# Macaron block: ternary feed-forward halves around rotary block-causal multi-head attention

A Trainium2 kernel in raw Bass, and a series of changes to it. Each change is traced through the code, then its result is given.

For each of two batches the kernel runs a layer-normalised ternary feed-forward half step, 16-head attention with rotary embedding, and a second feed-forward half step, with all engine streams written by hand. The attention part is a software pipeline of `LAST_STEP` steps: projections of a group of four heads go into PSUM bank `pp`, are rotated through `t1` and `rot`, split into two float16 parts in `rhl`, and moved by sync through the DRAM buffer `spread` into one of three `qst`/`kst` sets. One group later a first score product gives row maxima, which are transposed through `pp` into `mrows` and moved into `qst`; another group later a second score product feeds the exponentials `probs`, their sums in `psum` and the context in `acc`. The helpers `proj_after`, `max_head`, `b_unit` and `ctx_half` place each stage at a fixed lag in its engine's program. Counting semaphores, raised by the producing instruction or transfer, are what order the engines.

## The inputs

The reference program's inputs, by name, type and shape:

~~~text
L0_attn_x: float32 [2, 1024, 512]
L0_attn_w_q: float32 [512, 512]
L0_attn_w_k: float32 [512, 512]
L0_attn_w_v: float32 [512, 512]
L0_attn_w_o: float32 [512, 512]
L0_ffn_weight: float32 [512, 512]
L0_ffn_bias: float32 [512]
L0_ffn_ln_gamma: float32 [512]
L0_ffn_ln_beta: float32 [512]
~~~

## The kernel

This version passes the check below.

~~~python
from contextlib import ExitStack
import concourse.bass as bass
from concourse import mybir
F32 = mybir.dt.float32
F16 = mybir.dt.float16
ALU = mybir.AluOpType
ACT = mybir.ActivationFunctionType
AX = mybir.AxisListType
BATCH, T, C, HEADS = 2, 1024, 512, 16
D = C // HEADS
P = 128
TILES = T // P
CC = C // P
HALF = 512
BLOCKS = T // HALF
GH = P // D
GROUPS = HEADS // GH
SETS = 3
LN_EPS = 1e-5
Q_EPS = 1e-5
W_SCALE = 64.0
QK_SCALE = 16.0
CTX_SCALE = 16.0
EXP_SCALE = float(D) ** -0.5 / (QK_SCALE * QK_SCALE)
MAX_SCALE = 2048.0
MASK_ROW = 3 * D
MAX_ROW = MASK_ROW + TILES
ROWS_A = MAX_ROW
ROWS_B = MAX_ROW + 2
STEPS = 48
A_START, B_START = 6, 16
SUM_LAG, PV_LAG = 6, 8
P_PLACES = 3
A_ORDER = [(i, half) for i in range(TILES) for half in range(i // 4 + 1)]
A_UNITS = len(A_ORDER)
B_ORDER = [(half, j) for half in range(BLOCKS) for j in range(4 * half + 4)]
LAST_STEP = STEPS * (GROUPS + 2) + B_START + PV_LAG + 2
O_START = STEPS * (GROUPS + 1) + B_START + 28
DVE_LINKS = 3 * TILES + 2 * HEADS
def macaron(nc, x, w_q, w_k, w_v, w_o, w_f, bias, gamma, beta, cos_t, sin_t, ident_in, ident16_in,
            q_rows, k_rows, spread, out):
    ctx = ExitStack()
    with ctx:
        def sb(name, shape, dt):
            return ctx.enter_context(nc.sbuf_tensor(name, shape, dt))
        def sem(name):
            return ctx.enter_context(nc.semaphore(name))
        xs = sb("xs", [P, TILES, C], F32)
        xh = sb("xh", [P, CC, T], F16)
        xl = sb("xl", [P, CC, T], F16)
        vs = sb("vs", [P, TILES, C], F32)
        ch = sb("ch", [P, GROUPS, T], F16)
        cl = sb("cl", [P, GROUPS, T], F16)
        wh = sb("wh", [P, 4, CC, C], F16)
        wl = sb("wl", [P, 4, CC, C], F16)
        wt = sb("wt", [P, CC, C], F16)
        cos_s = sb("cos_s", [P, T], F32)
        sin_s = sb("sin_s", [P, T], F32)
        qst = sb("qst", [P, SETS, GH, T], F16)
        kst = sb("kst", [P, SETS, GH, T], F16)
        rhl = sb("rhl", [P, 2, 2, HALF], F16)
        t1 = sb("t1", [P, 2, HALF], F32)
        big = sb("big", [P, 32 * 256], F32)
        y = big[:, 0:4096].rearrange("p (b t c) -> p b t c", b=2, t=4)
        f = big[:, 4096:8192].rearrange("p (b c n) -> p b c n", b=BLOCKS, c=CC)
        probs = big[:, 0:6144].rearrange("p (s h n) -> p s h n", s=P_PLACES, h=GH)
        rot = big[:, 6144:7168].rearrange("p (s n) -> p s n", s=2)
        rec = big[:, 7168:7680]
        cf = big[:, 7680:8192]
        fh, fl = xh, xl
        stage = [xs[:, 4:8, :],
                 qst[:, 0, :, :].rearrange("p h t -> p (h t)").bitcast(F32).rearrange("p (a b) -> p a b", a=4),
                 ch[:, :, :].rearrange("p g t -> p (g t)").bitcast(F32).rearrange("p (a b) -> p a b", a=4),
                 cl[:, :, :].rearrange("p g t -> p (g t)").bitcast(F32).rearrange("p (a b) -> p a b", a=4)]
        wf_s = xs[:, 0:4, :]
        wtg = xl[:, 0:2, :].rearrange("p a t -> p (a t)").rearrange("p (a b) -> p a b", a=4)
        biasb = sb("biasb", [P, C], F32)
        ident = sb("ident", [P, P], F32)
        ident16 = sb("ident16", [P, P], F16)
        ones = sb("ones", [P, P], F32)
        gam = sb("gam", [P, CC], F32)
        bet = sb("bet", [P, CC], F32)
        sums = sb("sums", [P, 4], F32)
        stats = sb("stats", [P, TILES, 6], F32)
        mv = sb("mv", [P, TILES, 2], F32)
        var_e = sb("var_e", [P, TILES], F32)
        half_neg = sb("half_neg", [P, TILES], F32)
        rstd = sb("rstd", [P, TILES], F32)
        rmax = sb("rmax", [P, HEADS * A_UNITS], F32)
        mparts = sb("mparts", [P, 2, 2, TILES], F16)
        mrows = sb("mrows", [2 * TILES, 2, P], F16)
        hold = sb("hold", [P, 6], F32)
        bank = [ctx.enter_context(nc.psum_tensor(f"bank{i}", [P, HALF], F32)) for i in range(8)]
        pa = bank[0:3]
        pb = bank[3:5]
        acc = bank[5]
        psum = bank[6]
        pp = bank[7]
        tr = [t[:, :] for t in bank[0:4]]
        pf = [bank[4], bank[6]]
        pv = [bank[5], bank[6]]
        pw = [bank[7], bank[2]] * 2 + [bank[7], bank[5]] * 2
        s_const = sem("s_const")
        s_bias = sem("s_bias")
        s_w = [sem(f"s_w{i}") for i in range(5)]
        s_rows = sem("s_rows")
        s_pool0 = sem("s_pool0")
        s_abs = sem("s_abs")
        s_tot = sem("s_tot")
        s_tern = sem("s_tern")
        s_wh = sem("s_wh")
        s_wl = sem("s_wl")
        s_x = [sem(f"s_x{i}") for i in range(BLOCKS)]
        s_link = sem("s_link")
        s_aggr = sem("s_aggr")
        s_var = sem("s_var")
        s_rstd = sem("s_rstd")
        s_y = sem("s_y")
        s_xb = sem("s_xb")
        s_ytr = sem("s_ytr")
        s_f = sem("s_f")
        s_fl = sem("s_fl")
        s_ffn = sem("s_ffn")
        s_xup = sem("s_xup")
        s_xtr = sem("s_xtr")
        s_xh = sem("s_xh")
        s_xl = sem("s_xl")
        s_v = sem("s_v")
        s_vs = sem("s_vs")
        s_proj = sem("s_proj")
        s_rot = sem("s_rot")
        s_spread = [sem(f"s_spread{i}") for i in range(2)]
        s_rope = sem("s_rope")
        s_rh = sem("s_rh")
        s_rl = sem("s_rl")
        s_stack = [sem(f"s_stack{i}") for i in range(4)]
        s_qa = sem("s_qa")
        s_max = sem("s_max")
        s_mp = sem("s_mp")
        s_mtr = sem("s_mtr")
        s_mrows = sem("s_mrows")
        s_mdma = [sem(f"s_mdma{i}") for i in range(GH)]
        s_qb = sem("s_qb")
        s_eb = sem("s_eb")
        s_sum = sem("s_sum")
        s_pv = sem("s_pv")
        s_ln = sem("s_ln")
        s_rec = sem("s_rec")
        s_cf = sem("s_cf")
        s_ch = sem("s_ch")
        s_cl = sem("s_cl")
        s_o = sem("s_o")
        s_oup = sem("s_oup")
        s_out = sem("s_out")
        STORED = 16 * TILES
        block = ctx.enter_context(nc.Block())
        def proj_unit(k, lag=0):
            g, r = divmod(k - lag, STEPS)
            if 0 <= g < GROUPS and r % A_UNITS < 6:
                return g, r // A_UNITS, r % A_UNITS
        def proj_after(k, lag):
            u = proj_unit(k, lag)
            return u[:2] if u and u[2] == 5 else None
        def v_unit(k, lag=0):
            g, r = divmod(k - lag, STEPS)
            if 0 <= g < BLOCKS and r % A_UNITS >= 6:
                return 4 * g + r // A_UNITS, r % A_UNITS - 6
        def o_unit(k, lag=0):
            r, i = divmod(k - lag - O_START, 6)
            if 0 <= r < 4:
                return r, i
        def a_unit(k):
            g, r = divmod(k - A_START, STEPS)
            if 1 <= g <= GROUPS:
                return g - 1, r // A_UNITS, *A_ORDER[r % A_UNITS]
        def max_head(k, lag):
            t = a_unit(k - lag)
            return t[:2] if t and t[2:] == A_ORDER[-1] else None
        def b_unit(k):
            g, r = divmod(k - B_START, STEPS)
            if 2 <= g < GROUPS + 2:
                half, j = B_ORDER[r // GH]
                q0 = max(half * HALF, j * P)
                return g - 2, r // GH, r % GH, half, j, q0, (half + 1) * HALF - q0
        def pv_step(k, lag):
            t = b_unit(k - lag)
            return (t[0], t[1], *t[3:]) if t and t[2] == 0 else None
        def ctx_half(k, lag=1):
            s = pv_step(k - lag, PV_LAG)
            return (s[0], s[2]) if s and s[3] == 4 * s[2] + 3 else None
        @block.sync
        def _(sp):
            sp.dma_start(wf_s, w_f.rearrange("(a p) o -> p a o", p=P)).then_inc(s_w[4], 16)
            sp.sem_inc(s_o, 1)
            sp.sem_inc(s_out, 16)
            with sp.Fori(0, BATCH) as b:
                sp.wait_ge(s_o, b * TILES + 1)
                for bl in range(BLOCKS):
                    sp.dma_start(vs[:, 4 * bl:4 * bl + 4, :],
                                 x[bass.ds(b, 1), bl * HALF:(bl + 1) * HALF, :].rearrange("b (t p) c -> p (b t) c", p=P)
                                 ).then_inc(s_x[bl], 16)
                for k in range(LAST_STEP):
                    if u := proj_after(k, 6):
                        g, m = u
                        n = 4 * g + m
                        sp.wait_ge(s_rl, b * 16 + n + 1)
                        if n >= 2:
                            g2, m2 = divmod(n - 2, 4)
                            sp.wait_ge(s_stack[m2], (b * GROUPS + g2 + 1) * 16)
                        low, again = (slice(0, 3, 2), 1) if m % 2 else (slice(0, 2), 2)
                        sp.dma_start(spread[n % 2, low].rearrange("a p t -> p a t"), rhl[:, n % 2, :, :]
                                     ).then_inc(s_spread[n % 2], 16)
                        sp.dma_start(spread[n % 2, again], rhl[:, n % 2, 0, :]).then_inc(s_spread[n % 2], 16)
                    if u := proj_after(k, 9):
                        g, m = u
                        n = 4 * g + m
                        dst, cols = (kst if m % 2 else qst), slice(m // 2 * HALF, (m // 2 + 1) * HALF)
                        sp.wait_ge(s_spread[n % 2], (b * 8 + n // 2 + 1) * 32)
                        if g >= SETS:
                            sp.wait_ge(s_qb, b * STEPS * GROUPS + STEPS * (g - SETS + 1))
                        sp.dma_start(dst[0:MASK_ROW, g % SETS, :, cols],
                                     spread[n % 2].rearrange("a (d h) t -> (a d) h t", h=GH)).then_inc(s_stack[m], 16)
                    if e := max_head(k, 6):
                        g, h = e
                        n = GH * g + h
                        sp.wait_ge(s_mrows, b * 16 + n + 1)
                        sp.dma_start(qst[MAX_ROW:ROWS_B, g % SETS, h, :], mrows[:, n % 2, :]).then_inc(s_mdma[h], 16)
        @block.gpsimd
        def _(pool):
            pool.memset(ones[:, :], 1.0).then_inc(s_pool0, 1)
            pool.memset(half_neg[:, :], -0.5).then_inc(s_pool0, 1)
            pool.wait_ge(s_pool0, 2)
            pool.wait_ge(s_bias, 16)
            pool.tensor_scalar(biasb[:, :], biasb[:, :], 0.5, None, ALU.mult).then_inc(s_pool0, 1)
            pool.wait_ge(s_pool0, 3)
            with pool.Fori(0, BATCH) as b:
                def rstd_of(bl, i):
                    cols = slice(4 * bl, 4 * bl + 4)
                    pool.wait_ge(s_var, b * 6 + i + 1)
                    pool.tensor_tensor(rstd[:, cols], var_e[:, cols], half_neg[:, cols], ALU.pow).then_inc(s_rstd, 1)
                def add_bias(bl, n, rows):
                    pool.wait_ge(s_y, b * 24 + n)
                    for r in range(4 * bl, 4 * bl + 4):
                        pool.tensor_tensor(xs[:, r, :], rows[:, r, :], biasb[:, :], ALU.add).then_inc(s_xb, 1)
                rstd_of(0, 0)
                rstd_of(1, 1)
                pool.wait_ge(s_out, b * STORED + 16)
                add_bias(0, 4, vs)
                add_bias(1, 8, vs)
                rstd_of(0, 2)
                rstd_of(1, 3)
                for k in range(LAST_STEP):
                    if u := proj_after(k, 2):
                        n = 4 * u[0] + u[1]
                        pool.wait_ge(s_rot, b * 16 + n + 1)
                        pool.tensor_tensor(t1[:, n % 2, :], t1[:, n % 2, :], rot[:, n % 2, :], ALU.add).then_inc(s_rope, 1)
                    if u := proj_after(k, 5):
                        n = 4 * u[0] + u[1]
                        pool.wait_ge(s_rh, b * 16 + n + 1)
                        pool.tensor_tensor(rhl[:, n % 2, 1, :], t1[:, n % 2, :], rhl[:, n % 2, 0, :], ALU.subtract
                                           ).then_inc(s_rl, 1)
                    if c := ctx_half(k, 5):
                        g, half = c
                        cols = slice(half * HALF, (half + 1) * HALF)
                        pool.wait_ge(s_ch, b * 8 + 2 * g + half + 1)
                        pool.tensor_tensor(cl[:, g, cols], cf, ch[:, g, cols], ALU.subtract).then_inc(s_cl, 1)
                for bl in range(BLOCKS):
                    rstd_of(bl, 4 + bl)
                    add_bias(bl, 20 + 4 * bl, xs)
                pool.wait_ge(s_xup, b * 16 + 16)
        @block.scalar
        def _(act):
            nc.scalar.preload_act_table_set("natural_log_exp_and_others")
            for i, w in enumerate((w_q, w_k, w_v, w_o)):
                act.dma_start(stage[i], w.rearrange("(a p) o -> p a o", p=P)).then_inc(s_w[i], 16)
            act.dma_start(biasb[:, :], bias.broadcast_to([P, C])).then_inc(s_bias, 16)
            act.dma_start(ident[:, :], ident_in).then_inc(s_const, 16)
            act.dma_start(ident16[:, :], ident16_in).then_inc(s_const, 16)
            act.dma_start(gam[:, :], gamma).then_inc(s_const, 16)
            act.dma_start(bet[:, :], beta).then_inc(s_const, 16)
            act.dma_start(cos_s[:, :], cos_t).then_inc(s_const, 16)
            act.dma_start(sin_s[:, :], sin_t).then_inc(s_const, 16)
            for i in range(4):
                act.wait_ge(s_w[i], 16)
                nc.scalar.activation(wh[:, i, :, :], stage[i], ACT.Copy, scale=W_SCALE).then_inc(s_wh, 1)
            act.wait_ge(s_wl, 2)
            for stack, first, last, rows in ((qst, MASK_ROW, MAX_ROW, q_rows), (kst, MASK_ROW, ROWS_B, k_rows)):
                act.dma_start(stack[first:last, :, :, :].rearrange("r s h t -> r (s h) t"),
                              rows.rearrange("r (a t) -> r a t", a=1).broadcast_to([last - first, SETS * GH, T])
                              ).then_inc(s_rows, 16)
            with act.Fori(0, BATCH) as b:
                def scale_shift(n_t):
                    bl = n_t // CC % 2
                    cols = slice(bl * HALF, (bl + 1) * HALF)
                    for cc in range(CC):
                        act.wait_ge(s_ytr, b * 16 + n_t + cc + 1)
                        nc.scalar.activation(fh[:, cc, cols], tr[cc], ACT.Identity, bias=bet[:, cc:cc + 1],
                                             scale=gam[:, cc:cc + 1])
                        nc.scalar.activation(f[:, bl, cc, :], tr[cc], ACT.Identity, bias=bet[:, cc:cc + 1],
                                             scale=gam[:, cc:cc + 1]).then_inc(s_f, 1)
                def x_high(bl):
                    for cc in range(CC):
                        act.wait_ge(s_xtr, b * 8 + CC * bl + cc + 1)
                        nc.scalar.activation(xh[:, cc, bl * HALF:(bl + 1) * HALF], tr[cc], ACT.Copy).then_inc(s_xh, 1)
                act.wait_ge(s_const, 16 * 6)
                scale_shift(0)
                scale_shift(CC)
                x_high(0)
                x_high(1)
                for k in range(LAST_STEP):
                    if (v := v_unit(k, 1)) and v[1] == 5:
                        r = v[0]
                        act.wait_ge(s_v, b * TILES + r + 1)
                        nc.scalar.activation(vs[:, r, :], pv[r % 2][:, :], ACT.Copy, scale=1.0 / W_SCALE).then_inc(s_vs, 1)
                    if t := b_unit(k):
                        g, st, h, half, j, q0, n = t
                        u = STEPS * g + GH * st + h
                        act.wait_ge(s_qb, b * 192 + u + 1)
                        if 12 * g + st >= P_PLACES:
                            act.wait_ge(s_pv, b * 48 + 12 * g + st + 1 - P_PLACES)
                        nc.scalar.activation(probs[:, st % P_PLACES, h, 0:n], pb[u % 2][:, 0:n], ACT.Exp,
                                             scale=EXP_SCALE).then_inc(s_eb, 1)
                    if u := proj_after(k, 4):
                        n = 4 * u[0] + u[1]
                        act.wait_ge(s_rope, b * 16 + n + 1)
                        if n >= 2:
                            act.wait_ge(s_spread[n % 2], (b * 8 + n // 2) * 32)
                        nc.scalar.activation(rhl[:, n % 2, 0, :], t1[:, n % 2, :], ACT.Copy).then_inc(s_rh, 1)
                    if c := ctx_half(k, 0):
                        n = 2 * c[0] + c[1]
                        act.wait_ge(s_sum, b * 48 + 12 * c[0] + 4 + 8 * c[1])
                        if n:
                            act.wait_ge(s_cf, b * 8 + n)
                        nc.scalar.activation(rec, psum[:, :], ACT.Ln).then_inc(s_ln, 1)
                        act.wait_ge(s_ln, b * 8 + n + 1)
                        nc.scalar.activation(rec, rec, ACT.Exp, scale=-1.0).then_inc(s_rec, 1)
                    if c := ctx_half(k, 4):
                        g, half = c
                        act.wait_ge(s_cf, b * 8 + 2 * g + half + 1)
                        nc.scalar.activation(ch[:, g, half * HALF:(half + 1) * HALF], cf, ACT.Copy).then_inc(s_ch, 1)
                scale_shift(2 * CC)
                scale_shift(3 * CC)
                for r in range(TILES):
                    act.wait_ge(s_xup, b * 16 + TILES + r + 1)
                    act.dma_start(out[bass.ds(b, 1), r * P:(r + 1) * P, :].rearrange("b p c -> p (b c)"), xs[:, r, :]).then_inc(s_out, 16)
            act.wait_ge(s_out, BATCH * STORED + 16)
        @block.vector
        def _(dve):
            dve.wait_ge(s_w[4], 16)
            nc.vector.tensor_reduce(sums[:, 0:1], wf_s, AX.XY, ALU.add, apply_absolute_value=True).then_inc(s_abs, 1)
            dve.wait_ge(s_tot, 1)
            nc.vector.tensor_scalar(sums[:, 1:2], pp[:, 0:1], 1.0 / (C * C), Q_EPS, ALU.mult, ALU.add).then_inc(s_abs, 1)
            dve.wait_ge(s_abs, 2)
            nc.vector.tensor_scalar(sums[:, 2:3], sums[:, 1:2], 0.5, None, ALU.mult).then_inc(s_abs, 1)
            nc.vector.tensor_scalar(sums[:, 3:4], sums[:, 1:2], -0.5, None, ALU.mult).then_inc(s_abs, 1)
            dve.wait_ge(s_abs, 4)
            nc.vector.tensor_scalar(wtg, wf_s, sums[:, 2:3], None, ALU.is_gt).then_inc(s_abs, 1)
            dve.wait_ge(s_abs, 5)
            nc.vector.scalar_tensor_tensor(wt[:, :, :], wf_s, sums[:, 3:4], wtg, ALU.is_lt, ALU.subtract).then_inc(s_tern, 1)
            for i in range(4):
                dve.wait_ge(s_wh, i + 1)
                nc.vector.scalar_tensor_tensor(wl[:, i, :, :], stage[i], W_SCALE, wh[:, i, :, :],
                                               ALU.mult, ALU.subtract).then_inc(s_wl, 1)
            with dve.Fori(0, BATCH) as b:
                links = [0]
                def link(ins):
                    links[0] += 1
                    ins.then_inc(s_link, 1)
                    dve.wait_ge(s_link, b * DVE_LINKS + links[0])
                def statistics(bl, n, mul, add, rows=xs):
                    for r in range(4 * bl, 4 * bl + 4):
                        last = nc.vector.bn_stats(stats[:, r, :], rows[:, r, :])
                        last = last.then_inc(s_link, 1)
                        links[0] += 1
                    dve.wait_ge(s_link, b * DVE_LINKS + links[0])
                    nc.vector.memset(hold[:, n - 1:n], 0.0)
                    for r in range(4 * bl, 4 * bl + 4):
                        nc.vector.bn_aggr(mv[:, r, :], stats[:, r, :]).then_inc(s_aggr, 1)
                    dve.wait_ge(s_aggr, b * 24 + 4 * n)
                    cols = slice(4 * bl, 4 * bl + 4)
                    nc.vector.tensor_scalar(var_e[:, cols], mv[:, cols, 1], mul, add, ALU.mult, ALU.add).then_inc(s_var, 1)
                def normalize(bl, n, n_tr, rows=xs):
                    dve.wait_ge(s_rstd, b * 6 + n)
                    if n_tr:
                        dve.wait_ge(*n_tr)
                    for r in range(4 * bl, 4 * bl + 4):
                        nc.vector.tensor_scalar(y[:, bl, r % 4, :], rows[:, r, :], mv[:, r, 0:1], rstd[:, r:r + 1],
                                                ALU.subtract, ALU.mult).then_inc(s_y, 1)
                def f_low(n):
                    bl = n // CC % 2
                    cols = slice(bl * HALF, (bl + 1) * HALF)
                    for cc in range(CC):
                        dve.wait_ge(s_f, b * 16 + n + cc + 1)
                        nc.vector.tensor_tensor(fl[:, cc, cols], f[:, bl, cc, :], fh[:, cc, cols], ALU.subtract
                                                ).then_inc(s_fl, 1)
                def ffn_update(bl, n):
                    for i, r in enumerate(range(4 * bl, 4 * bl + 4)):
                        dve.wait_ge(s_ffn, b * 16 + n + i + 1)
                        dve.wait_ge(s_xb, b * 16 + n + i + 1)
                        nc.vector.scalar_tensor_tensor(xs[:, r, :], pf[r % 2][:, :], -0.5, xs[:, r, :],
                                                       ALU.mult, ALU.add).then_inc(s_xup, 1)
                def attention_update(r):
                    dve.wait_ge(s_o, b * TILES + r + 2)
                    nc.vector.scalar_tensor_tensor(xs[:, r, :], pw[r][:, :], 1.0 / (CTX_SCALE * W_SCALE),
                                                   xs[:, r, :], ALU.mult, ALU.add).then_inc(s_oup, 1)
                TWICE = (1 + LN_EPS, LN_EPS * LN_EPS)
                for bl in range(BLOCKS):
                    dve.wait_ge(s_x[bl], b * 16 + 16)
                    statistics(bl, 1 + bl, *TWICE, vs)
                for bl in range(BLOCKS):
                    normalize(bl, 1 + bl, None, vs)
                for bl in range(BLOCKS):
                    f_low(4 * bl)
                for bl in range(BLOCKS):
                    ffn_update(bl, 4 * bl)
                    dve.wait_ge(s_xup, b * 16 + 4 * bl + 4)
                    statistics(bl, 3 + bl, 1.0, LN_EPS)
                for bl in range(BLOCKS):
                    normalize(bl, 3 + bl, (s_ytr, b * 16 + 4 * bl + 4))
                for bl in range(BLOCKS):
                    for cc in range(CC):
                        n = CC * bl + cc
                        dve.wait_ge(s_xh, b * 8 + n + 1)
                        cols = slice(bl * HALF, (bl + 1) * HALF)
                        nc.vector.tensor_tensor(xl[:, cc, cols], tr[cc], xh[:, cc, cols], ALU.subtract).then_inc(s_xl, 1)
                for k in range(LAST_STEP):
                    if t := a_unit(k):
                        g, h, i, half = t
                        u = STEPS * g + k - A_START - STEPS * (g + 1)
                        at = A_UNITS * (GH * g + h) + i + 4 * half
                        dve.wait_ge(s_qa, b * 192 + u + 1)
                        n = min(HALF, (i + 1) * P - half * HALF)
                        nc.vector.tensor_reduce(rmax[:, at:at + 1], pa[u % 3][:, 0:n], AX.X, ALU.max,
                                                negate=True).then_inc(s_max, 1)
                    if u := proj_after(k, 1):
                        n = 4 * u[0] + u[1]
                        cols = slice(u[1] // 2 * HALF, (u[1] // 2 + 1) * HALF)
                        dve.wait_ge(s_proj, b * 16 + n + 1)
                        if n >= 2:
                            dve.wait_ge(s_rl, b * 16 + n - 1)
                        nc.vector.tensor_tensor(t1[:, n % 2, :], pp[:, :], cos_s[:, cols], ALU.mult)
                        H2 = P // 2
                        nc.vector.tensor_tensor(rot[0:H2, n % 2, :], pp[H2:P, :], sin_s[H2:P, cols], ALU.mult)
                        nc.vector.tensor_tensor(rot[H2:P, n % 2, :], pp[0:H2, :], sin_s[0:H2, cols], ALU.mult
                                                ).then_inc(s_rot, 1)
                    if (o := o_unit(k, 1)) and o[1] == 5:
                        attention_update(o[0])
                    if e := max_head(k, 1):
                        n = GH * e[0] + e[1]
                        s, at = n % 2, A_UNITS * n
                        dve.wait_ge(s_max, b * 192 + A_UNITS * (n + 1))
                        if n >= 2:
                            dve.wait_ge(s_mtr, b * 16 + n - 1)
                        link(nc.vector.tensor_tensor(rmax[:, at + 4:at + 8], rmax[:, at + 4:at + 8],
                                                     rmax[:, at + 8:at + 12], ALU.min))
                        link(nc.vector.tensor_scalar(mparts[:, s, 0, :], rmax[:, at:at + 8], 1.0 / MAX_SCALE, None, ALU.mult))
                        nc.vector.scalar_tensor_tensor(mparts[:, s, 1, :], rmax[:, at:at + 8], 1.0 / MAX_SCALE,
                                                       mparts[:, s, 0, :], ALU.mult, ALU.subtract).then_inc(s_mp, 1)
                    if e := max_head(k, 5):
                        n = GH * e[0] + e[1]
                        dve.wait_ge(s_mtr, b * 16 + n + 1)
                        if n >= 2:
                            g2, h2 = divmod(n - 2, GH)
                            dve.wait_ge(s_mdma[h2], (b * GROUPS + g2 + 1) * 16)
                        nc.vector.tensor_copy(mrows[:, n % 2, :], pp[0:2 * TILES, 0:P // 2].bitcast(F16)).then_inc(s_mrows, 1)
                    if c := ctx_half(k, 2):
                        n = 2 * c[0] + c[1]
                        dve.wait_ge(s_rec, b * 8 + n + 1)
                        dve.wait_ge(s_pv, b * 48 + 12 * c[0] + 4 + 8 * c[1])
                        if n:
                            dve.wait_ge(s_cl, b * 8 + n)
                        nc.vector.scalar_tensor_tensor(cf, acc[:, :], CTX_SCALE, rec, ALU.mult, ALU.mult).then_inc(s_cf, 1)
                dve.wait_ge(s_oup, b * TILES + 4)
                statistics(0, 5, *TWICE)
                normalize(0, 5, None)
                attention_update(4)
                attention_update(5)
                attention_update(6)
                f_low(8)
                attention_update(7)
                dve.wait_ge(s_oup, b * TILES + TILES)
                statistics(1, 6, *TWICE)
                normalize(1, 6, None)
                ffn_update(0, 8)
                f_low(12)
                ffn_update(1, 12)
                assert links[0] == DVE_LINKS, links
        @block.tensor
        def _(pe):
            pe.wait_ge(s_pool0, 1)
            pe.wait_ge(s_abs, 1)
            nc.tensor.matmul(pp[:, 0:1], ones[:, :], sums[:, 0:1], start=True, stop=True).then_inc(s_tot, 1)
            pe.wait_ge(s_const, 16 * 6)
            pe.wait_ge(s_tern, 1)
            pe.wait_ge(s_wl, 4)
            pe.wait_ge(s_rows, 32)
            with pe.Fori(0, BATCH) as b:
                def y_chunks(bl, s_done):
                    for cc in range(CC):
                        for r in range(4):
                            last = nc.tensor.transpose(tr[cc][:, r * P:(r + 1) * P], y[:, bl, r, cc * P:(cc + 1) * P],
                                                       ident[:, :])
                        last.then_inc(s_done, 1)
                def ffn_products(bl, n):
                    pe.wait_ge(s_fl, b * 16 + n + CC)
                    for i in range(4):
                        if n + i >= 2:
                            pe.wait_ge(s_xup, b * 16 + n + i - 1)
                        for a, part in enumerate((fh, fl)):
                            for cc in range(CC):
                                last = nc.tensor.matmul(pf[i % 2][:, :], part[:, cc, (4 * bl + i) * P:(4 * bl + i + 1) * P], wt[:, cc, :],
                                                        start=(a == 0 and cc == 0), stop=(a == 1 and cc == CC - 1))
                        last.then_inc(s_ffn, 1)
                def output_products(r, ns):
                    for n in ns:
                        a, g = divmod(n, GROUPS)
                        last = nc.tensor.matmul(pw[r][:, :], (ch, cl)[PASSES[a][0]][:, g, r * P:(r + 1) * P],
                                                (wh, wl)[PASSES[a][1]][:, 3, g, :], start=(n == 0), stop=(n == 3 * GROUPS - 1))
                    if ns[-1] == 3 * GROUPS - 1:
                        last.then_inc(s_o, 1)
                PASSES = [(0, 0), (1, 0), (0, 1)]
                pe.wait_ge(s_y, b * 24 + 4)
                y_chunks(0, s_ytr)
                pe.wait_ge(s_y, b * 24 + 8)
                pe.wait_ge(s_f, b * 16 + 4)
                y_chunks(1, s_ytr)
                ffn_products(0, 0)
                ffn_products(1, 4)
                for bl in range(BLOCKS):
                    pe.wait_ge(s_y, b * 24 + 12 + 4 * bl)
                    if bl:
                        pe.wait_ge(s_xl, b * 8 + 4)
                    else:
                        pe.wait_ge(s_f, b * 16 + 8)
                    y_chunks(bl, s_xtr)
                xp, wp = (xh, xl), (wh, wl)
                evacuated = 0
                transposed = 0
                for k in range(LAST_STEP):
                    if t := b_unit(k):
                        g, st, h, half, j, q0, n = t
                        u = STEPS * g + GH * st + h
                        if st == 0:
                            pe.wait_ge(s_mdma[h], (b * GROUPS + g + 1) * 16)
                        if u >= 2:
                            pe.wait_ge(s_eb, b * 192 + u - 1)
                        nc.tensor.matmul(pb[u % 2][:, 0:n], kst[0:ROWS_B, g % SETS, h, j * P:(j + 1) * P],
                                         qst[0:ROWS_B, g % SETS, h, q0:q0 + n], start=True, stop=True).then_inc(s_qb, 1)
                    if t := a_unit(k):
                        g, h, i, half = t
                        u = STEPS * g + k - A_START - STEPS * (g + 1)
                        if h == 0:
                            for m in range(2 + 2 * (i // 4)):
                                pe.wait_ge(s_stack[m], (b * GROUPS + g + 1) * 16)
                        if u >= 3:
                            pe.wait_ge(s_max, b * 192 + u - 2)
                        n = min(HALF, (i + 1) * P - half * HALF)
                        nc.tensor.matmul(pa[u % 3][:, 0:n], qst[0:ROWS_A, g % SETS, h, i * P:(i + 1) * P],
                                         kst[0:ROWS_A, g % SETS, h, half * HALF:half * HALF + n],
                                         start=True, stop=True).then_inc(s_qa, 1)
                    if u := proj_unit(k):
                        g, m, i = u
                        if i == 0:
                            if g == 0:
                                pe.wait_ge(s_xl, b * 8 + 4 * (m // 2) + 4)
                            if evacuated:
                                pe.wait_ge(s_rot, b * 16 + evacuated)
                            if transposed:
                                pe.wait_ge(s_mrows, b * 16 + transposed)
                        for n in (2 * i, 2 * i + 1):
                            a, cc = divmod(n, CC)
                            xw, ww = PASSES[a]
                            last = nc.tensor.matmul(pp[:, :], wp[ww][:, m % 2, cc, g * P:(g + 1) * P],
                                                    xp[xw][:, cc, m // 2 * HALF:(m // 2 + 1) * HALF],
                                                    start=(n == 0), stop=(n == 3 * CC - 1))
                        if i == 5:
                            last.then_inc(s_proj, 1)
                            evacuated += 1
                    if o := o_unit(k):
                        r, i = o
                        if i == 0 and r == 0:
                            pe.wait_ge(s_mrows, b * 16 + 16)
                            pe.wait_ge(s_max, b * 192 + 192)
                            pe.wait_ge(s_cl, b * 8 + 7)
                        if i == 0 and r >= 2:
                            pe.wait_ge(s_oup, b * TILES + r - 1)
                        output_products(r, (2 * i, 2 * i + 1))
                    if v := v_unit(k):
                        r, i = v
                        if i == 0:
                            if r == 0:
                                pe.wait_ge(s_xup, b * 16 + 8)
                            if r >= 2:
                                pe.wait_ge(s_vs, b * TILES + r - 1)
                            if r >= 4:
                                pe.wait_ge(s_xl, b * 8 + 8)
                        for n in (2 * i, 2 * i + 1):
                            a, cc = divmod(n, CC)
                            last = nc.tensor.matmul(pv[r % 2][:, :], xp[PASSES[a][0]][:, cc, r * P:(r + 1) * P],
                                                    wp[PASSES[a][1]][:, 2, cc, :], start=(n == 0), stop=(n == 3 * CC - 1))
                        if i == 5:
                            last.then_inc(s_v, 1)
                    if e := max_head(k, 4):
                        n = GH * e[0] + e[1]
                        if evacuated:
                            pe.wait_ge(s_rot, b * 16 + evacuated)
                        pe.wait_ge(s_mp, b * 16 + n + 1)
                        if transposed:
                            pe.wait_ge(s_mrows, b * 16 + transposed)
                        nc.tensor.transpose(pp[0:2 * TILES, 0:P // 2].bitcast(F16),
                                            mparts[:, n % 2, :, :].rearrange("p a t -> p (a t)"),
                                            ident16[:, :]).then_inc(s_mtr, 1)
                        transposed += 1
                    if t := pv_step(k, SUM_LAG):
                        g, st, half, j, q0, n = t
                        pe.wait_ge(s_eb, b * 192 + STEPS * g + GH * (st + 1))
                        if st == 0 and g == 0:
                            pe.wait_ge(s_vs, b * TILES + TILES)
                        if j == 0 and (g or half):
                            pe.wait_ge(s_ln, b * 8 + 2 * g + half)
                        for h in range(GH):
                            last = nc.tensor.matmul(psum[h * D:(h + 1) * D, q0 - half * HALF:HALF], ones[:, 0:D],
                                                    probs[:, st % P_PLACES, h, 0:n], start=(j == 0), stop=(j == 4 * half + 3),
                                                    skip_group_check=True)
                        last.then_inc(s_sum, 1)
                    if t := pv_step(k, PV_LAG):
                        g, st, half, j, q0, n = t
                        if j == 0 and (g or half):
                            pe.wait_ge(s_cf, b * 8 + 2 * g + half)
                        for h in range(GH):
                            last = nc.tensor.matmul(acc[h * D:(h + 1) * D, q0 - half * HALF:HALF],
                                                    vs[:, j, (GH * g + h) * D:(GH * g + h + 1) * D],
                                                    probs[:, st % P_PLACES, h, 0:n], start=(j == 0), stop=(j == 4 * half + 3),
                                                    skip_group_check=True)
                        last.then_inc(s_pv, 1)
                pe.wait_ge(s_cl, b * 8 + 8)
                for r in range(4, TILES):
                    pe.wait_ge(s_oup, b * TILES + r - 1)
                    output_products(r, range(3 * GROUPS))
                    if r == 5:
                        pe.wait_ge(s_y, b * 24 + 20)
                        y_chunks(0, s_ytr)
                ffn_products(0, 8)
                pe.wait_ge(s_y, b * 24 + 24)
                pe.wait_ge(s_f, b * 16 + 12)
                y_chunks(1, s_ytr)
                ffn_products(1, 12)
                pe.wait_ge(s_xup, b * 16 + 16)
_INS = ["L0_attn_x", "L0_attn_w_q", "L0_attn_w_k", "L0_attn_w_v", "L0_attn_w_o", "L0_ffn_weight",
        "L0_ffn_bias", "L0_ffn_ln_gamma", "L0_ffn_ln_beta"]
def _constants():
    import numpy as np
    inv = (np.float32(1.0) / np.power(np.float32(10000.0), np.arange(0, D, 2, dtype=np.float32) / np.float32(D))).astype(np.float32)
    freqs = np.outer(np.arange(T, dtype=np.float32), inv).astype(np.float32)
    unit = QK_SCALE / W_SCALE
    pair = np.arange(P) % (P // 2) // GH
    cos = (np.cos(freqs).astype(np.float32)[:, pair].T * np.float32(unit)).astype(np.float32)
    sign = np.where(np.arange(P) < P // 2, 1.0, -1.0).astype(np.float32)[:, None]
    sin = (np.sin(freqs).astype(np.float32)[:, pair].T * sign * np.float32(unit)).astype(np.float32)
    tok = np.arange(T)
    own = np.arange(TILES)[:, None] == tok[None, :] // P
    late = (tok % P >= 64)[None, :]
    q_rows = np.where(own & ~late, 32768.0, 0.0).astype(np.float16)
    k_rows = np.concatenate([np.where(own & late, -32768.0, 0.0), np.full((2, T), MAX_SCALE)]).astype(np.float16)
    return {"cos_t": np.ascontiguousarray(cos), "sin_t": np.ascontiguousarray(sin),
            "ident": np.eye(P, dtype=np.float32), "ident16": np.eye(P, dtype=np.float16),
            "q_rows": q_rows, "k_rows": k_rows}
def _by_halves(w):
    return w.reshape(GROUPS, GH, 2, D // 2, C).transpose(0, 2, 3, 1, 4).reshape(C, C)
def kernel(**inputs):
    import numpy as _np
    import concourse.bacc as _bacc
    from concourse import mybir as _mybir
    from concourse.bass_utils import run_bass_kernel_spmd as _run
    nc = _bacc.Bacc("TRN2", target_bir_lowering=False, num_devices=1)
    nc.disable_value_cache = True
    arrays, args = {}, []
    named = [(n, _np.asarray(inputs[n])) for n in _INS]
    named = [(n, _by_halves(a) if n[-3:] in ("w_q", "w_k") else a) for n, a in named]
    named = [(n, _np.ascontiguousarray(a.T if "_w" in n else a.reshape(CC, P).T if "_ln_" in n else a.reshape(1, C)
                                       if "_bias" in n else a)) for n, a in named] + list(_constants().items())
    for name, a in named:
        arrays[f"in_{name}_dram"] = a
        args.append(nc.dram_tensor(f"in_{name}_dram", a.shape, _mybir.dt.from_np(a.dtype), kind="ExternalInput").ap())
    out = nc.dram_tensor("out_0_dram", (BATCH, T, C), F32, kind="ExternalOutput").ap()
    spread = nc.dram_tensor("spread", (2, 3, P, HALF), F16, kind="Internal").ap()
    macaron(nc, *args, spread, out)
    r = _run(nc, [arrays], core_ids=[0])
    return r.results[0]["out_0_dram"]
~~~

## The check

Each version is built for the chip and then run in the instruction-level simulator with its race detector on. The run must end, and the outputs must be finite and agree with the reference within bounds. A version can fail by a data race (a PSUM bank conflict among them), a semaphore race, a deadlock, NaN or inf, wrong values, a read of memory that it has not written, or a refusal by the build. The simulator fills memory that was never written with NaN and refuses most reads of bytes that still belong to an earlier tile.

## Change 1, to the kernel above

~~~diff
--- before.py
+++ after.py
@@ -28,7 +28,7 @@
 ROWS_A = MAX_ROW
 ROWS_B = MAX_ROW + 2
 STEPS = 48
-A_START, B_START = 6, 16
+A_START, B_START = 6, 18
 SUM_LAG, PV_LAG = 6, 8
 P_PLACES = 3
 A_ORDER = [(i, half) for i in range(TILES) for half in range(i // 4 + 1)]
@@ -128,7 +128,9 @@
         s_v = sem("s_v")
         s_vs = sem("s_vs")
         s_proj = sem("s_proj")
+        s_cos = sem("s_cos")
         s_rot = sem("s_rot")
+        s_sin = sem("s_sin")
         s_spread = [sem(f"s_spread{i}") for i in range(2)]
         s_rope = sem("s_rope")
         s_rh = sem("s_rh")
~~~

The change moves `B_START` from 16 to 18, which also shifts `LAST_STEP` and `O_START`, and declares two semaphores, `s_cos` and `s_sin`, that nothing uses yet. Two things are to be checked: whether the last `ctx_half(k, 5)` still falls on a step below `LAST_STEP`, and whether the tensor engine can reach the `s_qb` count that sync awaits before refilling a `qst` or `kst` set without needing a later sync transfer.

With `PV_LAG` at 8, `LAST_STEP` is 48*6 + 18 + 8 + 2 = 316 and `O_START` is 48*5 + 18 + 28 = 286. The last `ctx_half` belongs to group 3, half 1, j = 7, where `r` is 44, so its score product sits at step 18 + 240 + 44 = 302. `ctx_half(k, 5)` adds 8 and 5 and lands on step 315, below 316, so `s_cl` still reaches 8 per batch. The `o_unit` rows fill steps 286 to 309.

Sync first waits on `s_qb` for g = 3, m = 0, at step 144 + 5 + 9 = 158, for a count of 48. The tensor engine issues group 0's 48 products at steps 114 to 161. They need group 0's `s_mdma`, issued by sync at steps 71, 83, 95 and 107. Group 2's row-maximum products, from step 150, need `s_stack` transfers issued by step 146. The vector copy into `mrows` for n = 7, step 154, needs n = 5's transfer, issued at 131. All of these precede 158, so the count arrives. No line waits on `s_cos` or `s_sin`.

Verdict: it passes the check.

Result: the version passed the check.

## Change 2, on top of change 1

~~~diff
--- before.py
+++ after.py
@@ -29,7 +29,7 @@
 ROWS_B = MAX_ROW + 2
 STEPS = 48
 A_START, B_START = 6, 18
-SUM_LAG, PV_LAG = 6, 8
+SUM_LAG, PV_LAG = 5, 7
 P_PLACES = 3
 A_ORDER = [(i, half) for i in range(TILES) for half in range(i // 4 + 1)]
 A_UNITS = len(A_ORDER)
@@ -222,7 +222,7 @@
                             sp.wait_ge(s_qb, b * STEPS * GROUPS + STEPS * (g - SETS + 1))
                         sp.dma_start(dst[0:MASK_ROW, g % SETS, :, cols],
                                      spread[n % 2].rearrange("a (d h) t -> (a d) h t", h=GH)).then_inc(s_stack[m], 16)
-                    if e := max_head(k, 6):
+                    if e := max_head(k, 7):
                         g, h = e
                         n = GH * g + h
                         sp.wait_ge(s_mrows, b * 16 + n + 1)
@@ -254,7 +254,11 @@
                 for k in range(LAST_STEP):
                     if u := proj_after(k, 2):
                         n = 4 * u[0] + u[1]
+                        cols = slice(u[1] // 2 * HALF, (u[1] // 2 + 1) * HALF)
                         pool.wait_ge(s_rot, b * 16 + n + 1)
+                        pool.tensor_tensor(rot[:, n % 2, :], rot[:, n % 2, :], sin_s[:, cols], ALU.mult).then_inc(s_sin, 1)
+                        pool.wait_ge(s_cos, b * 16 + n + 1)
+                        pool.wait_ge(s_sin, b * 16 + n + 1)
                         pool.tensor_tensor(t1[:, n % 2, :], t1[:, n % 2, :], rot[:, n % 2, :], ALU.add).then_inc(s_rope, 1)
                     if u := proj_after(k, 5):
                         n = 4 * u[0] + u[1]
@@ -322,6 +326,21 @@
                             act.wait_ge(s_pv, b * 48 + 12 * g + st + 1 - P_PLACES)
                         nc.scalar.activation(probs[:, st % P_PLACES, h, 0:n], pb[u % 2][:, 0:n], ACT.Exp,
                                              scale=EXP_SCALE).then_inc(s_eb, 1)
+                    if e := max_head(k, 6):
+                        n = GH * e[0] + e[1]
+                        act.wait_ge(s_mtr, b * 16 + n + 1)
+                        if n >= 2:
+                            g2, h2 = divmod(n - 2, GH)
+                            act.wait_ge(s_mdma[h2], (b * GROUPS + g2 + 1) * 16)
+                        nc.scalar.activation(mrows[:, n % 2, :], pp[0:2 * TILES, 0:P // 2].bitcast(F16), ACT.Copy).then_inc(s_mrows, 1)
+                    if u := proj_after(k, 1):
+                        n = 4 * u[0] + u[1]
+                        act.wait_ge(s_proj, b * 16 + n + 1)
+                        if n >= 2:
+                            act.wait_ge(s_rope, b * 16 + n - 1)
+                        H2 = P // 2
+                        nc.scalar.activation(rot[0:H2, n % 2, :], pp[H2:P, :], ACT.Copy)
+                        nc.scalar.activation(rot[H2:P, n % 2, :], pp[0:H2, :], ACT.Copy).then_inc(s_rot, 1)
                     if u := proj_after(k, 4):
                         n = 4 * u[0] + u[1]
                         act.wait_ge(s_rope, b * 16 + n + 1)
@@ -437,14 +456,10 @@
                     if u := proj_after(k, 1):
                         n = 4 * u[0] + u[1]
                         cols = slice(u[1] // 2 * HALF, (u[1] // 2 + 1) * HALF)
-                        dve.wait_ge(s_proj, b * 16 + n + 1)
+                        dve.wait_ge(s_rot, b * 16 + n + 1)
                         if n >= 2:
                             dve.wait_ge(s_rl, b * 16 + n - 1)
-                        nc.vector.tensor_tensor(t1[:, n % 2, :], pp[:, :], cos_s[:, cols], ALU.mult)
-                        H2 = P // 2
-                        nc.vector.tensor_tensor(rot[0:H2, n % 2, :], pp[H2:P, :], sin_s[H2:P, cols], ALU.mult)
-                        nc.vector.tensor_tensor(rot[H2:P, n % 2, :], pp[0:H2, :], sin_s[0:H2, cols], ALU.mult
-                                                ).then_inc(s_rot, 1)
+                        nc.vector.tensor_tensor(t1[:, n % 2, :], pp[:, :], cos_s[:, cols], ALU.mult).then_inc(s_cos, 1)
                     if (o := o_unit(k, 1)) and o[1] == 5:
                         attention_update(o[0])
                     if e := max_head(k, 1):
@@ -458,13 +473,6 @@
                         link(nc.vector.tensor_scalar(mparts[:, s, 0, :], rmax[:, at:at + 8], 1.0 / MAX_SCALE, None, ALU.mult))
                         nc.vector.scalar_tensor_tensor(mparts[:, s, 1, :], rmax[:, at:at + 8], 1.0 / MAX_SCALE,
                                                        mparts[:, s, 0, :], ALU.mult, ALU.subtract).then_inc(s_mp, 1)
-                    if e := max_head(k, 5):
-                        n = GH * e[0] + e[1]
-                        dve.wait_ge(s_mtr, b * 16 + n + 1)
-                        if n >= 2:
-                            g2, h2 = divmod(n - 2, GH)
-                            dve.wait_ge(s_mdma[h2], (b * GROUPS + g2 + 1) * 16)
-                        nc.vector.tensor_copy(mrows[:, n % 2, :], pp[0:2 * TILES, 0:P // 2].bitcast(F16)).then_inc(s_mrows, 1)
                     if c := ctx_half(k, 2):
                         n = 2 * c[0] + c[1]
                         dve.wait_ge(s_rec, b * 8 + n + 1)
@@ -566,6 +574,7 @@
                             if g == 0:
                                 pe.wait_ge(s_xl, b * 8 + 4 * (m // 2) + 4)
                             if evacuated:
+                                pe.wait_ge(s_cos, b * 16 + evacuated)
                                 pe.wait_ge(s_rot, b * 16 + evacuated)
                             if transposed:
                                 pe.wait_ge(s_mrows, b * 16 + transposed)
@@ -602,9 +611,10 @@
                                                     wp[PASSES[a][1]][:, 2, cc, :], start=(n == 0), stop=(n == 3 * CC - 1))
                         if i == 5:
                             last.then_inc(s_v, 1)
-                    if e := max_head(k, 4):
+                    if e := max_head(k, 5):
                         n = GH * e[0] + e[1]
                         if evacuated:
+                            pe.wait_ge(s_cos, b * 16 + evacuated)
                             pe.wait_ge(s_rot, b * 16 + evacuated)
                         pe.wait_ge(s_mp, b * 16 + n + 1)
                         if transposed:
@@ -657,7 +667,7 @@
     unit = QK_SCALE / W_SCALE
     pair = np.arange(P) % (P // 2) // GH
     cos = (np.cos(freqs).astype(np.float32)[:, pair].T * np.float32(unit)).astype(np.float32)
-    sign = np.where(np.arange(P) < P // 2, 1.0, -1.0).astype(np.float32)[:, None]
+    sign = np.where(np.arange(P) < P // 2, -1.0, 1.0).astype(np.float32)[:, None]
     sin = (np.sin(freqs).astype(np.float32)[:, pair].T * sign * np.float32(unit)).astype(np.float32)
     tok = np.arange(T)
     own = np.arange(TILES)[:, None] == tok[None, :] // P
~~~

The change moves the half-swapping copies of `pp` and the `mrows` copy to the scalar engine and the sine product to gpsimd, and shifts several lags. Two things are to be checked: whether each row of `rot` meets a sine of the right sign in `sin_s`, and whether every read of `pp` by scalar and vector ends before the tensor engine overwrites it.

`sign` now gives `sin_s` -1 in rows 0 to 63 and +1 in rows 64 to 127; `pair` makes rows p and p + 64 equal in magnitude. Scalar fills `rot[0:H2]` from `pp[H2:P]`, and gpsimd multiplies by `sin_s` of the same row, giving -sin there and +sin below. In the version it starts from, `pp[H2:P]` met `sin_s[H2:P]`, which was also -sin. The add follows `s_cos` and `s_sin` at n + 1, so both terms are complete.

Scalar's second copy raises `s_rot`, and the first stands ahead of it in a strict FIFO queue. Vector's cosine product reads `pp` only after `s_rot` reaches n + 1, then raises `s_cos`, so the two never share the bank. The tensor engine waits for both counts at `evacuated` before the next projection and before each transpose. The `mrows` read follows `s_mtr`, and `s_mrows` at `transposed` guards the next write. Output products in that bank wait for `s_mrows` 16. `LAST_STEP` is 315 and the last `ctx_half(k, 5)` is step 314; sync's `mrows` transfer for n = 7, step 156, precedes its `s_qb` wait at 158.

Verdict: it passes the check.

Result: the version passed the check.

## Change 3, on top of change 2

~~~diff
--- before.py
+++ after.py
@@ -456,7 +456,7 @@
                     if u := proj_after(k, 1):
                         n = 4 * u[0] + u[1]
                         cols = slice(u[1] // 2 * HALF, (u[1] // 2 + 1) * HALF)
-                        dve.wait_ge(s_rot, b * 16 + n + 1)
+                        dve.wait_ge(s_proj, b * 16 + n + 1)
                         if n >= 2:
                             dve.wait_ge(s_rl, b * 16 + n - 1)
                         nc.vector.tensor_tensor(t1[:, n % 2, :], pp[:, :], cos_s[:, cols], ALU.mult).then_inc(s_cos, 1)
~~~

The change makes the vector engine's cosine product wait on `s_proj` instead of `s_rot`. Two things are to be checked: whether the vector read of `pp` is kept from meeting the scalar engine's copies from the same PSUM bank into `rot`, and whether the tensor engine's waits on `s_cos` and `s_rot` cover both readers before `pp` is overwritten.

`s_proj` reaches b*16 + n + 1 when the last projection matmul into `pp`, bank 7, completes. Two engines now wait for that same count: scalar, before its copies into `rot`, and vector, before `nc.vector.tensor_tensor(t1[:, n % 2, :], pp[:, :], cos_s[:, cols], ALU.mult)`. Scalar's other wait, `s_rope` at n - 1, reaches back only to projection n - 2's cosine product. Vector's other wait, `s_rl` at n - 1, also concerns n - 2. At n = 0 neither of these exists. Once the count arrives, vector reads all 128 partitions while scalar's first copy reads partitions 64 to 127, and no line orders the two.

The Trainium skill's PSUM page says that two engines on one bank and 32-partition quadrant collide even when both only read: the chip raises an error and the colliding reads mostly return wrong data.

The tensor engine still waits for `s_cos` and `s_rot` at `evacuated`, so both reads end before `pp` is overwritten. The race is between the two readers, first in partitions 64 to 127, from the first projection on.

Verdict: it fails with a data race.

Result: the version failed with a data race.

~~~text
PsumBankConflict: PSUM bank conflict (core 0): Activation READ(bank7) and the earlier DVE READ(bank7) both use PSUM bank 7, partitions 64-95, and nothing orders them: the earlier instruction is DVE instruction #91 and engine Activation is only synchronized with DVE instructions through #86. Two engines may not access one 2048-byte PSUM bank within the same 32-partition quadrant at the same time, reads included and whether or not their bytes overlap (here partitions 0-127 on DVE and 64-127 on Activation): the bank is one single-ported RAM per partition and the hardware does not arbitrate. On trn2 the NEFF runs to completion and NRT reports TRAINIUM_NC_ERROR_TYPE_PSUM_COLLISION (NRT_EXEC_COMPLETED_WITH_ERR, code 1004), a colliding read can return corrupted data and a colliding Activation or DVE write is mostly dropped; measured for every pairing of a PE write, an Activation read or write and a DVE read or write in one block, clean across quadrants and across banks. Order the two with a semaphore wait, or put them on different banks. (neuron-cc's scheduler fences such pairs, in a pass concourse does not run; Tile serializes the accesses to each PSUM bank.)
[cut]
~~~

## Change 4, on top of change 2

~~~diff
--- before.py
+++ after.py
@@ -29,7 +29,7 @@
 ROWS_B = MAX_ROW + 2
 STEPS = 48
 A_START, B_START = 6, 18
-SUM_LAG, PV_LAG = 5, 7
+SUM_LAG, PV_LAG = 6, 8
 P_PLACES = 3
 A_ORDER = [(i, half) for i in range(TILES) for half in range(i // 4 + 1)]
 A_UNITS = len(A_ORDER)
@@ -202,7 +202,7 @@
                                  x[bass.ds(b, 1), bl * HALF:(bl + 1) * HALF, :].rearrange("b (t p) c -> p (b t) c", p=P)
                                  ).then_inc(s_x[bl], 16)
                 for k in range(LAST_STEP):
-                    if u := proj_after(k, 6):
+                    if u := proj_after(k, 7):
                         g, m = u
                         n = 4 * g + m
                         sp.wait_ge(s_rl, b * 16 + n + 1)
@@ -213,7 +213,7 @@
                         sp.dma_start(spread[n % 2, low].rearrange("a p t -> p a t"), rhl[:, n % 2, :, :]
                                      ).then_inc(s_spread[n % 2], 16)
                         sp.dma_start(spread[n % 2, again], rhl[:, n % 2, 0, :]).then_inc(s_spread[n % 2], 16)
-                    if u := proj_after(k, 9):
+                    if u := proj_after(k, 10):
                         g, m = u
                         n = 4 * g + m
                         dst, cols = (kst if m % 2 else qst), slice(m // 2 * HALF, (m // 2 + 1) * HALF)
@@ -222,7 +222,7 @@
                             sp.wait_ge(s_qb, b * STEPS * GROUPS + STEPS * (g - SETS + 1))
                         sp.dma_start(dst[0:MASK_ROW, g % SETS, :, cols],
                                      spread[n % 2].rearrange("a (d h) t -> (a d) h t", h=GH)).then_inc(s_stack[m], 16)
-                    if e := max_head(k, 7):
+                    if e := max_head(k, 6):
                         g, h = e
                         n = GH * g + h
                         sp.wait_ge(s_mrows, b * 16 + n + 1)
@@ -260,7 +260,7 @@
                         pool.wait_ge(s_cos, b * 16 + n + 1)
                         pool.wait_ge(s_sin, b * 16 + n + 1)
                         pool.tensor_tensor(t1[:, n % 2, :], t1[:, n % 2, :], rot[:, n % 2, :], ALU.add).then_inc(s_rope, 1)
-                    if u := proj_after(k, 5):
+                    if u := proj_after(k, 6):
                         n = 4 * u[0] + u[1]
                         pool.wait_ge(s_rh, b * 16 + n + 1)
                         pool.tensor_tensor(rhl[:, n % 2, 1, :], t1[:, n % 2, :], rhl[:, n % 2, 0, :], ALU.subtract
@@ -326,7 +326,7 @@
                             act.wait_ge(s_pv, b * 48 + 12 * g + st + 1 - P_PLACES)
                         nc.scalar.activation(probs[:, st % P_PLACES, h, 0:n], pb[u % 2][:, 0:n], ACT.Exp,
                                              scale=EXP_SCALE).then_inc(s_eb, 1)
-                    if e := max_head(k, 6):
+                    if e := max_head(k, 5):
                         n = GH * e[0] + e[1]
                         act.wait_ge(s_mtr, b * 16 + n + 1)
                         if n >= 2:
@@ -341,7 +341,7 @@
                         H2 = P // 2
                         nc.scalar.activation(rot[0:H2, n % 2, :], pp[H2:P, :], ACT.Copy)
                         nc.scalar.activation(rot[H2:P, n % 2, :], pp[0:H2, :], ACT.Copy).then_inc(s_rot, 1)
-                    if u := proj_after(k, 4):
+                    if u := proj_after(k, 5):
                         n = 4 * u[0] + u[1]
                         act.wait_ge(s_rope, b * 16 + n + 1)
                         if n >= 2:
@@ -575,7 +575,6 @@
                                 pe.wait_ge(s_xl, b * 8 + 4 * (m // 2) + 4)
                             if evacuated:
                                 pe.wait_ge(s_cos, b * 16 + evacuated)
-                                pe.wait_ge(s_rot, b * 16 + evacuated)
                             if transposed:
                                 pe.wait_ge(s_mrows, b * 16 + transposed)
                         for n in (2 * i, 2 * i + 1):
@@ -611,11 +610,10 @@
                                                     wp[PASSES[a][1]][:, 2, cc, :], start=(n == 0), stop=(n == 3 * CC - 1))
                         if i == 5:
                             last.then_inc(s_v, 1)
-                    if e := max_head(k, 5):
+                    if e := max_head(k, 4):
                         n = GH * e[0] + e[1]
                         if evacuated:
                             pe.wait_ge(s_cos, b * 16 + evacuated)
-                            pe.wait_ge(s_rot, b * 16 + evacuated)
                         pe.wait_ge(s_mp, b * 16 + n + 1)
                         if transposed:
                             pe.wait_ge(s_mrows, b * 16 + transposed)
~~~

The change restores the sum and PV lags, delays the `rhl`, `spread` and stack stages by one step, advances the `mrows` stages by one, and drops the tensor engine's `s_rot` waits. Two things are to be checked: whether `s_cos` alone proves that the scalar copies into `rot` have finished reading `pp`, and whether the shifted stages leave no cycle of waits among the engines.

`dve.wait_ge(s_rot, b * 16 + n + 1)` stands before the cosine product that raises `s_cos`. `s_rot` is raised by the second of scalar's two copies out of `pp`, and the Trainium skill's PSUM page calls the ScalarE queue strict FIFO, so the first copy is ahead of it. A count of n + 1 on `s_cos` therefore requires both copies and the vector read. The tensor engine waits for `s_cos` at `evacuated` in both places where `s_rot` went, so every reader of a projection is covered.

Let e be the step of a projection's last matmul. The copies and then the cosine product come at e + 1, the add at e + 2, `rhl` high at e + 5, low at e + 6, `spread` at e + 7, stacks at e + 10; each needs an earlier stage. Transpose, `mrows` copy and transfer take lags 4, 5 and 6. Only `s_qb` looks ahead: sync at step 159 awaits 48, reached at tensor step 161. By then group 2's stacks (through step 147) and `s_mdma` through n = 7 (step 155) are issued; n = 8's rows first serve a product at step 210. No circle closes.

Verdict: it passes the check.

Result: the version passed the check.

## Change 5, on top of change 2

~~~diff
--- before.py
+++ after.py
@@ -29,7 +29,7 @@
 ROWS_B = MAX_ROW + 2
 STEPS = 48
 A_START, B_START = 6, 18
-SUM_LAG, PV_LAG = 5, 7
+SUM_LAG, PV_LAG = 6, 8
 P_PLACES = 3
 A_ORDER = [(i, half) for i in range(TILES) for half in range(i // 4 + 1)]
 A_UNITS = len(A_ORDER)
@@ -202,7 +202,7 @@
                                  x[bass.ds(b, 1), bl * HALF:(bl + 1) * HALF, :].rearrange("b (t p) c -> p (b t) c", p=P)
                                  ).then_inc(s_x[bl], 16)
                 for k in range(LAST_STEP):
-                    if u := proj_after(k, 6):
+                    if u := proj_after(k, 8):
                         g, m = u
                         n = 4 * g + m
                         sp.wait_ge(s_rl, b * 16 + n + 1)
@@ -213,7 +213,7 @@
                         sp.dma_start(spread[n % 2, low].rearrange("a p t -> p a t"), rhl[:, n % 2, :, :]
                                      ).then_inc(s_spread[n % 2], 16)
                         sp.dma_start(spread[n % 2, again], rhl[:, n % 2, 0, :]).then_inc(s_spread[n % 2], 16)
-                    if u := proj_after(k, 9):
+                    if u := proj_after(k, 11):
                         g, m = u
                         n = 4 * g + m
                         dst, cols = (kst if m % 2 else qst), slice(m // 2 * HALF, (m // 2 + 1) * HALF)
@@ -222,7 +222,7 @@
                             sp.wait_ge(s_qb, b * STEPS * GROUPS + STEPS * (g - SETS + 1))
                         sp.dma_start(dst[0:MASK_ROW, g % SETS, :, cols],
                                      spread[n % 2].rearrange("a (d h) t -> (a d) h t", h=GH)).then_inc(s_stack[m], 16)
-                    if e := max_head(k, 7):
+                    if e := max_head(k, 6):
                         g, h = e
                         n = GH * g + h
                         sp.wait_ge(s_mrows, b * 16 + n + 1)
@@ -260,7 +260,7 @@
                         pool.wait_ge(s_cos, b * 16 + n + 1)
                         pool.wait_ge(s_sin, b * 16 + n + 1)
                         pool.tensor_tensor(t1[:, n % 2, :], t1[:, n % 2, :], rot[:, n % 2, :], ALU.add).then_inc(s_rope, 1)
-                    if u := proj_after(k, 5):
+                    if u := proj_after(k, 7):
                         n = 4 * u[0] + u[1]
                         pool.wait_ge(s_rh, b * 16 + n + 1)
                         pool.tensor_tensor(rhl[:, n % 2, 1, :], t1[:, n % 2, :], rhl[:, n % 2, 0, :], ALU.subtract
@@ -326,7 +326,7 @@
                             act.wait_ge(s_pv, b * 48 + 12 * g + st + 1 - P_PLACES)
                         nc.scalar.activation(probs[:, st % P_PLACES, h, 0:n], pb[u % 2][:, 0:n], ACT.Exp,
                                              scale=EXP_SCALE).then_inc(s_eb, 1)
-                    if e := max_head(k, 6):
+                    if e := max_head(k, 5):
                         n = GH * e[0] + e[1]
                         act.wait_ge(s_mtr, b * 16 + n + 1)
                         if n >= 2:
@@ -341,7 +341,7 @@
                         H2 = P // 2
                         nc.scalar.activation(rot[0:H2, n % 2, :], pp[H2:P, :], ACT.Copy)
                         nc.scalar.activation(rot[H2:P, n % 2, :], pp[0:H2, :], ACT.Copy).then_inc(s_rot, 1)
-                    if u := proj_after(k, 4):
+                    if u := proj_after(k, 5):
                         n = 4 * u[0] + u[1]
                         act.wait_ge(s_rope, b * 16 + n + 1)
                         if n >= 2:
@@ -575,7 +575,6 @@
                                 pe.wait_ge(s_xl, b * 8 + 4 * (m // 2) + 4)
                             if evacuated:
                                 pe.wait_ge(s_cos, b * 16 + evacuated)
-                                pe.wait_ge(s_rot, b * 16 + evacuated)
                             if transposed:
                                 pe.wait_ge(s_mrows, b * 16 + transposed)
                         for n in (2 * i, 2 * i + 1):
@@ -611,11 +610,10 @@
                                                     wp[PASSES[a][1]][:, 2, cc, :], start=(n == 0), stop=(n == 3 * CC - 1))
                         if i == 5:
                             last.then_inc(s_v, 1)
-                    if e := max_head(k, 5):
+                    if e := max_head(k, 4):
                         n = GH * e[0] + e[1]
                         if evacuated:
                             pe.wait_ge(s_cos, b * 16 + evacuated)
-                            pe.wait_ge(s_rot, b * 16 + evacuated)
                         pe.wait_ge(s_mp, b * 16 + n + 1)
                         if transposed:
                             pe.wait_ge(s_mrows, b * 16 + transposed)
~~~

The change restores the sum and PV lags, delays the `rhl` high part by one step and the low part, `spread` and stack stages by two, advances the `mrows` stages, and drops the tensor engine's `s_rot` waits. Two things are to be checked: whether `t1` and `rhl` slots stay untouched until their delayed readers finish, and whether `s_cos` alone orders the scalar reads of `pp` before its overwrite.

Let e be the step of a projection's last matmul: `rhl` high comes at e + 5, low at e + 7, `spread` at e + 8. From n = 2 on, vector rewrites `t1[:, n % 2, :]` only after `s_rl` reaches n - 1, raised by gpsimd's subtraction for n - 2. That subtraction waited for `s_rh`, so scalar's read of the slot is over too. Scalar rewrites `rhl` after `s_spread[n % 2]` reaches (b*8 + n//2)*32. Each projection adds two transfers of 16, and no further transfer on that semaphore is issued before this write, so the count means both transfers of n - 2 have landed. Gpsimd's low write follows `s_rh`. Both slots hold.

`s_cos` is raised by a vector instruction behind `dve.wait_ge(s_rot, b * 16 + n + 1)`, and `s_rot` by the second scalar copy in a strict FIFO queue. So `s_cos` at `evacuated` implies that both copies and the cosine read have left `pp`, before projection and transpose alike.

Sync's stack stage for g = 3 waits at step 160 for `s_qb` 48, reached at tensor step 161 with stacks through step 148 and `s_mdma` through step 155 already issued.

Verdict: it passes the check.

Result: the version passed the check.

## Change 6, on top of change 2

~~~diff
--- before.py
+++ after.py
@@ -202,7 +202,7 @@
                                  x[bass.ds(b, 1), bl * HALF:(bl + 1) * HALF, :].rearrange("b (t p) c -> p (b t) c", p=P)
                                  ).then_inc(s_x[bl], 16)
                 for k in range(LAST_STEP):
-                    if u := proj_after(k, 6):
+                    if u := proj_after(k, 8):
                         g, m = u
                         n = 4 * g + m
                         sp.wait_ge(s_rl, b * 16 + n + 1)
@@ -213,7 +213,7 @@
                         sp.dma_start(spread[n % 2, low].rearrange("a p t -> p a t"), rhl[:, n % 2, :, :]
                                      ).then_inc(s_spread[n % 2], 16)
                         sp.dma_start(spread[n % 2, again], rhl[:, n % 2, 0, :]).then_inc(s_spread[n % 2], 16)
-                    if u := proj_after(k, 9):
+                    if u := proj_after(k, 11):
                         g, m = u
                         n = 4 * g + m
                         dst, cols = (kst if m % 2 else qst), slice(m // 2 * HALF, (m // 2 + 1) * HALF)
@@ -222,7 +222,7 @@
                             sp.wait_ge(s_qb, b * STEPS * GROUPS + STEPS * (g - SETS + 1))
                         sp.dma_start(dst[0:MASK_ROW, g % SETS, :, cols],
                                      spread[n % 2].rearrange("a (d h) t -> (a d) h t", h=GH)).then_inc(s_stack[m], 16)
-                    if e := max_head(k, 7):
+                    if e := max_head(k, 6):
                         g, h = e
                         n = GH * g + h
                         sp.wait_ge(s_mrows, b * 16 + n + 1)
@@ -260,7 +260,7 @@
                         pool.wait_ge(s_cos, b * 16 + n + 1)
                         pool.wait_ge(s_sin, b * 16 + n + 1)
                         pool.tensor_tensor(t1[:, n % 2, :], t1[:, n % 2, :], rot[:, n % 2, :], ALU.add).then_inc(s_rope, 1)
-                    if u := proj_after(k, 5):
+                    if u := proj_after(k, 7):
                         n = 4 * u[0] + u[1]
                         pool.wait_ge(s_rh, b * 16 + n + 1)
                         pool.tensor_tensor(rhl[:, n % 2, 1, :], t1[:, n % 2, :], rhl[:, n % 2, 0, :], ALU.subtract
@@ -326,7 +326,7 @@
                             act.wait_ge(s_pv, b * 48 + 12 * g + st + 1 - P_PLACES)
                         nc.scalar.activation(probs[:, st % P_PLACES, h, 0:n], pb[u % 2][:, 0:n], ACT.Exp,
                                              scale=EXP_SCALE).then_inc(s_eb, 1)
-                    if e := max_head(k, 6):
+                    if e := max_head(k, 5):
                         n = GH * e[0] + e[1]
                         act.wait_ge(s_mtr, b * 16 + n + 1)
                         if n >= 2:
@@ -341,7 +341,7 @@
                         H2 = P // 2
                         nc.scalar.activation(rot[0:H2, n % 2, :], pp[H2:P, :], ACT.Copy)
                         nc.scalar.activation(rot[H2:P, n % 2, :], pp[0:H2, :], ACT.Copy).then_inc(s_rot, 1)
-                    if u := proj_after(k, 4):
+                    if u := proj_after(k, 5):
                         n = 4 * u[0] + u[1]
                         act.wait_ge(s_rope, b * 16 + n + 1)
                         if n >= 2:
@@ -575,7 +575,6 @@
                                 pe.wait_ge(s_xl, b * 8 + 4 * (m // 2) + 4)
                             if evacuated:
                                 pe.wait_ge(s_cos, b * 16 + evacuated)
-                                pe.wait_ge(s_rot, b * 16 + evacuated)
                             if transposed:
                                 pe.wait_ge(s_mrows, b * 16 + transposed)
                         for n in (2 * i, 2 * i + 1):
@@ -611,11 +610,10 @@
                                                     wp[PASSES[a][1]][:, 2, cc, :], start=(n == 0), stop=(n == 3 * CC - 1))
                         if i == 5:
                             last.then_inc(s_v, 1)
-                    if e := max_head(k, 5):
+                    if e := max_head(k, 4):
                         n = GH * e[0] + e[1]
                         if evacuated:
                             pe.wait_ge(s_cos, b * 16 + evacuated)
-                            pe.wait_ge(s_rot, b * 16 + evacuated)
                         pe.wait_ge(s_mp, b * 16 + n + 1)
                         if transposed:
                             pe.wait_ge(s_mrows, b * 16 + transposed)
~~~

The change keeps the sum and PV lags, delays the `rhl`, `spread` and stack stages by one or two steps, advances the `mrows` stages by one, and drops the tensor engine's `s_rot` waits. Two things are to be checked: whether a met `s_cos` count implies the matching `s_rot` count before `pp` is overwritten, and whether sync's `s_qb` wait at its later step closes no cycle with the `s_mdma` transfers.

The two scalar copies out of `pp` sit in ScalarE's queue, strict FIFO by the Trainium skill's PSUM page, and the second raises `s_rot`. Vector passes `dve.wait_ge(s_rot, b * 16 + n + 1)` before its own read of `pp`, and that read raises `s_cos`. A met `s_cos` count of n + 1 thus contains the `s_rot` count of n + 1. The tensor engine keeps `pe.wait_ge(s_cos, b * 16 + evacuated)` before each projection and each transpose, so no reader of a projection is left in `pp`.

For g = 3, m = 0 sync stops at step 144 + 5 + 11 = 160 until `s_qb` counts 48, which the tensor engine supplies at steps 114 to 161. Those products wait for group 0's `s_mdma`, issued at steps 71, 83, 95 and 107. Scalar's last `mrows` copy in that span, n = 7 at step 154, waits for n = 5's transfer, issued at 131. Group 2's stacks are issued by step 148. The stopped stack transfer itself serves products from step 198. The next transfer behind it is the `mrows` one for n = 8 at step 167, and its rows serve a product only from step 210. Nothing through step 161 needs either, so no cycle closes.

Verdict: it passes the check.

Result: the version passed the check.
